# A change to a kernel

A Trainium2 kernel in raw Bass. Each change is traced through the code before it is run; then its result is given, and at the end why.

## The inputs

From the reference program:

~~~python
kernel_name = 'mk_xattn_ffn_d1_seqx_r2_c2380f'
_drawn_inputs = setup_inputs
def setup_inputs(seed: int=0):
    np.random.seed(seed)
    _w = jnp.asarray
    def _rec_inputs():
        import jax
        import jax.numpy as jnp
        _rk = jax.random.key(seed)
        x = -0.0003929 + 0.9999 * jax.random.normal(jax.random.fold_in(_rk, 1), (8, 512, 2048), jnp.float32)
        _lenS = 512 - jax.random.randint(jax.random.fold_in(_rk, 7), (8,), 0, max(1, 512 // 4) + 1, jnp.int32)
        _lenS2 = 512 - jax.random.randint(jax.random.fold_in(_rk, 8), (8,), 0, max(1, 512 // 4) + 1, jnp.int32)
        _ctx_4096P = jax.random.normal(jax.random.fold_in(_rk, 11), (8, 16, 2048), jnp.float32)
        _ctx_4096c = jax.random.dirichlet(jax.random.fold_in(_rk, 511), 0.3 * jnp.ones((16,), jnp.float32), (8, 512))
        _ctx_4096t = jnp.einsum('bsk,bkd->bsd', _ctx_4096c, _ctx_4096P)
        _ctx_4096t = _ctx_4096t * jax.lax.rsqrt(jnp.mean(jnp.square(_ctx_4096t)) + 1e-12) * 0.953939
        ctx_4096 = 2.81802e-05 + 1.00001 * (_ctx_4096t + 0.3 * jax.random.normal(jax.random.fold_in(_rk, 611), (8, 512, 2048), jnp.float32))
        return (x, ctx_4096)
    x, ctx_4096 = _rec_inputs()
    def _L0_xattn_setup():
        import jax, jax.numpy as jnp
        import numpy as np
        EMB_DIM = 256
        HEADS = 8
        key = jax.random.key(seed)
        kq, kk, kv = jax.random.split(key, 3)
        B, C, N = (8, EMB_DIM, 2048)
        q = jax.random.normal(kq, (B, C, N), dtype=jnp.float32)
        k = jax.random.normal(kk, (B, C, N), dtype=jnp.float32)
        v = jax.random.normal(kv, (B, C, N), dtype=jnp.float32)
        return {'q': q, 'k': k, 'v': v}
    _L0_xattn_all = _L0_xattn_setup()
    _L0_xattn_in = {k: v for k, v in _L0_xattn_all.items() if k in ()}
    del _L0_xattn_all
    def _L0_ffn_setup():
        import jax, jax.numpy as jnp
        import numpy as np
        LORA_SCALE = 16.0 / jnp.sqrt(16.0)
        TOP_K = 2
        key = jax.random.key(seed)
        k1, k2, k3, k4 = jax.random.split(key, 4)
        B_, S, D, O, E, R = (4, 1024, 2048, 2048, 4, 16)
        x = jax.random.normal(k1, (B_, S, D), dtype=jnp.float32)
        router_w = jax.random.normal(k2, (E, D), dtype=jnp.float32) * 0.02
        A = jax.random.normal(k3, (E, R, D), dtype=jnp.float32) * 0.02
        B = jax.random.normal(k4, (O,), dtype=jnp.float32)
        B = jax.random.normal(k4, (E, O, R), dtype=jnp.float32) * 0.02
        return {'x': x, 'router_w': router_w, 'A': A, 'B': B}
    _L0_ffn_all = _L0_ffn_setup()
    _L0_ffn_in = {k: v for k, v in _L0_ffn_all.items() if k in ('router_w', 'A', 'B')}
    del _L0_ffn_all
    return {'x': x, 'ctx_4096': ctx_4096, 'L0_ffn_router_w': _L0_ffn_in['router_w'], 'L0_ffn_A': _L0_ffn_in['A'], 'L0_ffn_B': _L0_ffn_in['B']}
def setup_inputs(seed=0):
    import zlib
    import numpy as np
    out = dict(_drawn_inputs(seed))
    spreads = {}
    factors = {}
    for name, (base, spread) in spreads.items():
        noise = np.random.default_rng([zlib.crc32(name.encode()), seed]).standard_normal(out[name].shape)
        drawn = base * np.exp(spread * noise) if base else spread * noise
        out[name] = jnp.asarray(drawn.astype(out[name].dtype))
    for name, factor in factors.items():
        out[name] = (out[name] * factor).astype(out[name].dtype)
    return out
~~~

## The kernel

This version passes the check below. Parts that the changes do not touch are left out, as marked.

~~~python
from contextlib import ExitStack
import concourse.bass as bass
from concourse import mybir
P = 128
ALU = mybir.AluOpType
ACT = mybir.ActivationFunctionType
AX = mybir.AxisListType
F32 = mybir.dt.float32
F32R = mybir.dt.float32r
BF16 = mybir.dt.bfloat16
EPS = 1e-5
LORA_SCALE = 4.0
G = 4
CH = 4
NCH = G * CH
DH = 64
E = 4
R = 16
ER = E * R
NQ = ER + E + 1
COL_SUM = ER + E
COL_SQ = 72
COL_BEATS = 74
COL_RANK = COL_BEATS + 2 * E * E
COL_GREC = COL_RANK + E
COL_GSCALE = COL_GREC + 2
COL_MID = COL_GSCALE + 2
VW = P + 2
C_IDENT = 0
C_ONES = P
C_ORDER = 2 * P
C_HALF = 2 * P + 2 * E * E
C_WIDTH = C_HALF + 2
def after(eng, sem, value):
    if value > 0:
        eng.wait_ge(sem, value)
def xattn_lora_moe_kernel(nc, x, xt, ctxt, wt, bt, consts, out):
    N = x.shape[-1]
    NT = x.shape[0] * x.shape[1] // P
    NP = NT // 2
    W = N // G
# ... lines 42 to 44 left out
    FIRST = -8
    LAST = 4 * (NT - 1) + 29
    with ExitStack() as stack:
        def sb(name, shape, dt=F32):
            return stack.enter_context(nc.sbuf_tensor(name, shape, dt))
        def bank(name, shape=(P, 512)):
            return stack.enter_context(nc.psum_tensor(name, list(shape), F32))
        def sem(name):
            return stack.enter_context(nc.semaphore(name))
        ctx_sb = sb("ctx_sb", [P, 4, NCH // 2, VW, 2])
        ek_sb = sb("ek_sb", [P, 2, NCH, P])
        x_sb = sb("x_sb", [P, 4, N])
        y_sb = sb("y_sb", [P, 8, NCH, P])
        attnT = sb("attnT", [P, 4, W])
        sq_a = sb("sq_a", [P, 2, H2])
        sq_b = sb("sq_b", [P, H2])
        sq_sum = sb("sq_sum", [P, 2, P])
        junk = sb("junk", [P, N], BF16)
        max_n = sb("max_n", [P, 2, P])
        kmax = sb("kmax", [P, 2])
        kmax_row = sb("kmax_row", [P, 2, P])
        kv_sb = sb("kv_sb", [P, 2, DH + 2])
        rden = sb("rden", [P, 2, CH])
        rz = sb("rz", [P, 2])
        x_sum = sb("x_sum", [P, 4])
        negmean1 = sb("negmean1", [P, 4])
        x_sq = sb("x_sq", [P, 4])
        var1e = sb("var1e", [P, 4])
        rstd1 = sb("rstd1", [P, 4])
        nbias1 = sb("nbias1", [P, 4])
        negmean2 = sb("negmean2", [P, 2])
        ex2 = sb("ex2", [P, 2])
# ... lines 77 to 94 left out
        ident = cst[:, C_IDENT:C_IDENT + P]
        ones = cst[:, C_ONES:C_ONES + P]
        order_mask = cst[:, C_ORDER:C_ORDER + 2 * E * E]
        minus_half = cst[:, C_HALF:C_HALF + 1]
        b_rows = sq_a[:].rearrange("p h n -> p (h n)")
        kv_ps = [bank("kv_ps0"), bank("kv_ps1")]
        raw_ps = [bank("raw_ps0", (P, 2, 256)), bank("raw_ps1", (P, 2, 256))]
        num_ps = bank("num_ps", (P, 2, 512))
        delta_ps = bank("delta_ps")
        turn_ps = bank("turn_ps")
        ctx_landed = [sem(f"ctx_landed{i}") for i in range(4)]
        x_landed = [sem(f"x_landed{i}") for i in range(4)]
        y_landed = [sem(f"y_landed{i}") for i in range(8)]
        out_stored = [sem(f"out_stored{i}") for i in range(8)]
        last_stored = sem("last_stored")
        cst_landed = sem("cst_landed")
        w_landed = sem("w_landed")
        b_landed = sem("b_landed")
        maxT_done = sem("maxT_done")
        kmaxT_done = sem("kmaxT_done")
        kv_done = sem("kv_done")
        num_done = sem("num_done")
        raw_done = sem("raw_done")
        sq_done = sem("sq_done")
        sq_halved = sem("sq_halved")
        sq_folded = sem("sq_folded")
        sq_summed = sem("sq_summed")
        midT_done = sem("midT_done")
        delta_done = sem("delta_done")
        w_summed = sem("w_summed")
        tables_loaded = sem("tables_loaded")
        row_made = sem("row_made")
        x_summed = sem("x_summed")
        x_squared = sem("x_squared")
        ek_made = sem("ek_made")
        q_made = sem("q_made")
        sq_made = sem("sq_made")
        kv_copied = sem("kv_copied")
        gexp_made = sem("gexp_made")
        hi_made = sem("hi_made")
        w_mean_made = sem("w_mean_made")
        b_hi_made = sem("b_hi_made")
        max_made = sem("max_made")
        kmax_made = sem("kmax_made")
        negmean1_made = sem("negmean1_made")
        var1e_made = sem("var1e_made")
        nbias1_made = sem("nbias1_made")
        rz_made = sem("rz_made")
        rden_made = sem("rden_made")
        attn_made = sem("attn_made")
        out_made = sem("out_made")
        b_lo_made = sem("b_lo_made")
        negmean2_made = sem("negmean2_made")
# ... lines 148 to 168 left out
        rstd2_made = sem("rstd2_made")
        def tile_at(q, offset):
            t, g = divmod(q - offset, 4)
            return (t, g) if 0 <= t < NT else (None, g)
        def pair_at(q, offset):
            p, r = divmod(q - 4 - offset, 8)
            return p if r == 0 and 0 <= p < NP else None
        def delta_at(q):
            p, i = divmod(q - 21, 8)
            return (p, i) if 0 <= p < NP else (None, i)
        def chunks(g):
            return slice(g * CH, (g + 1) * CH)
        def cols(g):
            return slice(g * W, (g + 1) * W)
        def pair_slots(p):
            return slice(2 * (p % 4), 2 * (p % 4) + 2)
        block = stack.enter_context(nc.Block())
        @block.sync
        def _(sp):
            PIECES = 2
            CP = NCH // 2 // PIECES
            XW = N // PIECES
            YC = NCH // PIECES
            def load_ctx(t, k):
                c = slice(k * CP, (k + 1) * CP)
                sp.dma_start(ctx_sb[:, t % 4, c, :, :].rearrange("p a c b -> p a (c b)"),
                             ctxt[t][:, c, :, :].rearrange("p a c b -> p a (c b)")).then_inc(ctx_landed[t % 4], 16)
            def load_x(t, k):
                c = slice(k * XW, (k + 1) * XW)
                sp.dma_start(x_sb[:, t % 4, c], x_rows[t * P:(t + 1) * P, c]).then_inc(x_landed[t % 4], 16)
            def load_y(t, k):
                c = slice(k * YC, (k + 1) * YC)
                sp.dma_start(y_sb[:, t % 8, c, :], xt[t][:, c, :]).then_inc(y_landed[t % 8], 16)
            def store(t, k):
                c = slice(k * YC, (k + 1) * YC)
                sp.dma_start(out[t, :, c, :].rearrange("p j c -> p (j c)"),
                             y_sb[:, t % 8, c, :].rearrange("p j c -> p (j c)")).then_inc(out_stored[t % 8], 16)
            def store_last(i):
                c = slice(2 * i, 2 * i + 2)
                sp.dma_start(out[NT - 2:NT, :, c, :].rearrange("t p j c -> p t (j c)"),
                             y_sb[:, pair_slots(NP - 1), c, :].rearrange("p t j c -> p t (j c)")
                             ).then_inc(last_stored, 16)
            def whole(load, t):
                for k in range(PIECES):
                    load(t, k)
            def quarters_done(q, offset):
                return min(q - offset + 1, 4 * NT)
            sp.dma_start(cst[:], consts).then_inc(cst_landed, 16)
            whole(load_ctx, 0)
            whole(load_x, 0)
            whole(load_ctx, 1)
            sp.dma_start(w_sb[:], wt).then_inc(w_landed, 16)
            whole(load_x, 1)
            whole(load_ctx, 2)
            whole(load_y, 0)
            sp.dma_start(b_rows, bt).then_inc(b_landed, 16)
            whole(load_y, 1)
            whole(load_x, 2)
            whole(load_ctx, 3)
            STEP = 4 // PIECES
            for q in range(0, 4 * NT + 28, STEP):
                last = q + STEP - 1
                p, r = divmod(q - 26, 8)
                if 0 <= p < NP - 1:
                    t, k = 2 * p + r // STEP % 2, r // (2 * STEP)
                    after(sp, raw_done, quarters_done(q - 1, 7))
                    sp.wait_ge(out_made, 8 * p + 8 // PIECES * (k + 1))
                    store(t, k)
                t, r = divmod(q + 10, 4)
                if 3 <= t < NT:
                    after(sp, num_done, 4 * (t - 4) + r + STEP)
                    load_x(t, r // STEP)
                t, r = divmod(q, 4)
                if 2 <= t < NT:
                    after(sp, raw_done, quarters_done(q, 7))
                    if t >= 8:
                        sp.wait_ge(out_stored[t % 8], 16 * PIECES * (t // 8))
                    load_y(t, r // STEP)
                t, r = divmod(q + 16, 4)
                if t < NT:
                    sp.wait_ge(kv_done, 4 * (t - 4) + r + STEP)
                    load_ctx(t, r // STEP)
            for i in range(8):
                sp.wait_ge(out_made, 8 * (NP - 1) + i + 1)
                store_last(i)
            for k in range(8):
                uses = len(range(k, NT - 2, 8))
                sp.wait_ge(out_stored[k], 16 * PIECES * uses)
            sp.wait_ge(last_stored, 16 * 8)
        @block.gpsimd
        def _(pool):
            def shift(t, g):
                if t is None:
                    return
                if g == 0:
                    pool.wait_ge(row_made, t + 1)
                after(pool, kv_done, 4 * (t - 2) + g + 1)
                pool.tensor_tensor(ek_sb[:, t % 2, chunks(g), :].rearrange("p (a b) c -> p a b c", b=2),
                                   ctx_sb[:, t % 4, 2 * g:2 * g + 2, 1:P + 1, :].rearrange("p a c b -> p a b c"),
                                   kmax_row[:, t % 2, :].unsqueeze(1).unsqueeze(1).to_broadcast([P, 2, 2, P]),
                                   ALU.subtract).then_inc(shifted, 1)
            def add_x(t, g):
                if t is None:
                    return
                if g == 0:
                    pool.wait_ge(y_landed[t % 8], 32 * (t // 8 + 1))
                pool.wait_ge(attn_made, 4 * t + g + 1)
                y = y_sb[:, t % 8, chunks(g), :].rearrange("p j c -> p (j c)")
                pool.tensor_tensor(y, attnT[:, g, :], y, ALU.add).then_inc(x1_made, 1)
            def root1(q):
                t, g = tile_at(q, 0)
                if t is None or g:
                    return
                i = t % 4
                pool.wait_ge(var1e_made, t + 1)
                pool.tensor_tensor(rstd1[:, i:i + 1], var1e[:, i:i + 1], minus_half, ALU.pow).then_inc(rstd1_made, 1)
            def root2(q):
                p = pair_at(q, 13)
                if p is None:
                    return
                pool.wait_ge(negmean2_made, p + 1)
                pool.tensor_tensor(mean_sq[:], negmean2[:], negmean2[:], ALU.mult).then_inc(mean_sq_made, 1)
                pool.wait_ge(ex2_made, p + 1)
                pool.wait_ge(mean_sq_made, p + 1)
                pool.tensor_tensor(var2e[:], ex2[:], mean_sq[:], ALU.subtract).then_inc(var2e_made, 1)
                pool.wait_ge(var2e_made, p + 1)
                pool.tensor_tensor(rstd2[:], var2e[:], minus_half.to_broadcast([P, 2]),
                                   ALU.pow).then_inc(rstd2_made, 1)
            pool.memset(kv_sb[:], 1.0).then_inc(kv_ones_made, 1)
            pool.wait_ge(cst_landed, 16)
            for q in range(FIRST, LAST + 1):
                root1(q)
# ... lines 301 to 304 left out
        def _(pe):
            def turn_max(q):
                t, g = tile_at(q, -4)
                if t is None or g:
                    return
                pe.wait_ge(max_made, 4 * t + 4)
                after(pe, row_made, t)
                pe.transpose(turn_ps[:, 0:P], max_n[:, t % 2, :], ident).then_inc(maxT_done, 1)
            def spread_kmax(q):
                t, g = tile_at(q, -3)
                if t is None or g:
                    return
                pe.wait_ge(kmax_made, t + 1)
                pe.transpose(turn_ps[:, P:2 * P], kmax[:, t % 2:t % 2 + 1].to_broadcast([P, P]),
                             ident).then_inc(kmaxT_done, 1)
            def kv(t, g):
                if t is None:
                    return
                if g == 0:
                    after(pe, kv_copied, t - 1)
                    after(pe, sq_summed, min(t - 2, NT))
                if g % 2 == 0:
                    pe.wait_ge(ek_made, 2 * t + g // 2 + 1)
                for j in range(g * CH, (g + 1) * CH):
                    for h in range(2):
                        d = slice(h * DH, (h + 1) * DH)
                        v = slice(h * (DH + 1), (h + 1) * (DH + 1))
                        mm = pe.matmul(kv_ps[t % 2][d, h:h + DH + 1], ek_sb[:, t % 2, j, d],
                                       ctx_sb[:, t % 4, j // 2, v, j % 2],
                                       start=(j == 0), stop=(j == NCH - 1), skip_group_check=True)
                mm.then_inc(kv_done, 1)
            def numerator(t, g):
                if t is None:
                    return
                if g == 0:
                    pe.wait_ge(kv_copied, t + 1)
                if g % 2 == 0:
                    pe.wait_ge(q_made, 2 * t + g // 2 + 1)
                after(pe, attn_made, 4 * t + g)
                for j in range(CH):
                    c = g * CH + j
                    for h in range(2):
                        d = slice(h * DH, (h + 1) * DH)
                        for half in range(2):
                            n = slice(half * DH, (half + 1) * DH)
                            mm = pe.matmul(num_ps[n, h, j * (DH + 1):(j + 1) * (DH + 1)],
                                           x_sb[d, t % 4, c * P + half * DH:c * P + (half + 1) * DH],
                                           kv_sb[d, t % 2, 0:DH + 1], start=True, stop=True, skip_group_check=True)
                mm.then_inc(num_done, 1)
            def project(t, g):
                if t is None:
                    return
                p, odd = divmod(t, 2)
                if g == 0:
                    after(pe, lo_made, p - 1)
                    if t == 0:
                        pe.wait_ge(w_centred, 1)
                pe.wait_ge(x1_made, 4 * t + g + 1)
                for j in range(g * CH, (g + 1) * CH):
                    for half in range(2):
                        c = slice(half * DH, (half + 1) * DH)
                        mm = pe.matmul(raw_ps[p % 2][c, odd, 0:NQ], y_sb[:, t % 8, j, c], w_sb[:, j, :],
                                       start=(odd == 0 and j == 0), stop=(j == NCH - 1), skip_group_check=True)
                mm.then_inc(raw_done, 1)
            def fold_squares(q):
                t, g = tile_at(q, 10)
                if t is None or g:
                    return
                pe.wait_ge(sq_halved, t + 1)
                after(pe, kv_copied, min(t + 2, NT))
                for k in range(2):
                    for s in range(4):
                        at = (4 * k + s) * P
                        mm = pe.matmul(kv_ps[(t + 1) % 2][32 * s:32 * s + 32, 2 * P:3 * P], ones[:, 0:32],
                                       sq_b[:, at:at + P], start=(k == 0), stop=(k == 1), skip_group_check=True)
                mm.then_inc(sq_folded, 1)
            def sum_squares(q):
                t, g = tile_at(q, 12)
                if t is None or g:
                    return
                p, odd = divmod(t, 2)
                pe.wait_ge(sq_summed, t + 1)
                pe.matmul(raw_ps[p % 2][:, odd, COL_SQ:COL_SQ + 2], sq_sum[:, t % 2, :], ones[:, 0:2],
                          start=False, stop=True, skip_group_check=True).then_inc(sq_done, 1)
            def turn_mid(q):
                p = pair_at(q, 15)
                if p is None:
                    return
                pe.wait_ge(mid_made, 2 * p + 2)
                for d in range(2):
                    pe.transpose(raw_ps[p % 2][:, d, COL_MID:COL_MID + P], mid[:, d, :], ident).then_inc(midT_done, 1)
            def delta(p, i):
                if p is None:
                    return
                if i == 0:
                    pe.wait_ge(lo_made, p + 1)
                    if p == 0:
                        pe.wait_ge(b_hi_made, 1)
                        pe.wait_ge(b_lo_made, 4)
                after(pe, out_made, 8 * p + i)
                for k in range(2):
                    j = 2 * i + k
                    to = delta_ps[:, k * 2 * P:(k + 1) * 2 * P]
                    pe.matmul(to, b_hi[:, j * P:(j + 1) * P], midT[:, p % 2, :], start=True, stop=False)
                    mm = pe.matmul(to, b_lo[:, j * P:(j + 1) * P], midT[:, p % 2, :], start=False, stop=True)
                mm.then_inc(delta_done, 1)
            def sum_w():
                pe.wait_ge(w_landed, 16)
                for j in range(NCH):
                    mm = pe.matmul(raw_ps[1][:, 0, 0:NQ], ones, w_sb[:, j, :], start=(j == 0), stop=(j == NCH - 1))
                mm.then_inc(w_summed, 1)
            pe.wait_ge(cst_landed, 16)
            for _ in range(40):
                pe.transpose(raw_ps[0][:, 0, 0:P], ident, ident)
            for q in range(FIRST, LAST + 1):
                delta(*delta_at(q))
                turn_max(q)
                spread_kmax(q)
                sum_squares(q)
                if q == 1:
                    sum_w()
                numerator(*tile_at(q, 5))
                kv(*tile_at(q, 0))
                project(*tile_at(q, 7))
                fold_squares(q)
                turn_mid(q)
        @block.scalar
        def _(act):
            def spread_row(t):
                if not 0 <= t < NT:
                    return
                act.wait_ge(kmaxT_done, t + 1)
                after(act, shifted, 4 * (t - 1))
                act.activation(kmax_row[:, t % 2, :], turn_ps[:, P:2 * P], ACT.Copy).then_inc(row_made, 1)
            def sum_x(t):
                if not 0 <= t < NT:
                    return
                act.wait_ge(x_landed[t % 4], 32 * (t // 4 + 1))
                after(act, x_squared, t)
                act.activation(junk[:], x_sb[:, t % 4, :], ACT.Copy,
                               accum_out=x_sum[:, t % 4:t % 4 + 1]).then_inc(x_summed, 1)
            def square_x(t):
                if not 0 <= t < NT:
                    return
                act.wait_ge(negmean1_made, t + 1)
                act.activation(junk[:], x_sb[:, t % 4, :], ACT.Square, bias=negmean1[:, t % 4:t % 4 + 1],
                               accum_out=x_sq[:, t % 4:t % 4 + 1]).then_inc(x_squared, 1)
            def keys(t, h):
                if not 0 <= t < NT:
                    return
                act.wait_ge(shifted, 4 * t + 2 * h + 2)
                k = ek_sb[:, t % 2, 8 * h:8 * h + 8, :].rearrange("p j c -> p (j c)")
                act.activation(k, k, ACT.Exp).then_inc(ek_made, 1)
            def queries(t, h):
                if not 0 <= t < NT:
                    return
                act.wait_ge(nbias1_made, t + 1)
                half = x_sb[:, t % 4, h * H2:(h + 1) * H2]
                act.activation(half, half, ACT.Exp, bias=nbias1[:, t % 4:t % 4 + 1],
                               scale=rstd1[:, t % 4:t % 4 + 1]).then_inc(q_made, 1)
            def square_x1(t, h):
                if not 0 <= t < NT:
                    return
                act.wait_ge(x1_made, 4 * t + 2 * h + 2)
                after(act, sq_folded, t if h else t - 1)
                if t == 0 and h == 0:
                    act.wait_ge(b_lo_made, 4)
                to = sq_b[:] if h else sq_a[:, t % 2, :]
                act.activation(to, y_sb[:, t % 8, 8 * h:8 * h + 8, :].rearrange("p j c -> p (j c)"),
                               ACT.Square).then_inc(sq_made, 1)
            def copy_kv(t):
                if not 0 <= t < NT:
                    return
                act.wait_ge(rz_made, 2 * t + 2)
                after(act, num_done, 4 * (t - 1))
                if t == 0:
                    act.wait_ge(kv_ones_made, 1)
                act.activation(kv_sb[:, t % 2, 0:DH], kv_ps[t % 2][:, 1:DH + 1], ACT.Copy,
                               scale=rz[:, t % 2:t % 2 + 1]).then_inc(kv_copied, 1)
            def copy_squares(t):
                if not 0 <= t < NT:
                    return
                act.wait_ge(sq_folded, t + 1)
                after(act, sq_done, t - 1)
                act.activation(sq_sum[:, t % 2, :], kv_ps[(t + 1) % 2][:, 2 * P:3 * P], ACT.Copy,
                               scale=1.0 / 32.0).then_inc(sq_summed, 1)
            def gate_exp(q):
                p = pair_at(q, 14)
                if p is None:
                    return
                act.wait_ge(rstd2_made, p + 1)
                act.wait_ge(below_made, p + 1)
                for d in range(2):
                    act.activation(gexp[:, d, :], below_max[:, d, :], ACT.Exp,
                                   scale=rstd2[:, d:d + 1]).then_inc(gexp_made, 1)
            def mid_high(q):
                p = pair_at(q, 16)
                if p is None:
                    return
                act.wait_ge(midT_done, 2 * p + 2)
                after(act, delta_done, 8 * (p - 1))
                act.activation(midT[:, p % 2, :].rearrange("p (d c) -> p d c", d=2),
                               raw_ps[p % 2][:, :, COL_MID:COL_MID + P], ACT.Copy).then_inc(hi_made, 1)
            act.wait_ge(cst_landed, 16)
            act.activation(junk[:, 0:P], ident, ACT.Exp).then_inc(tables_loaded, 1)
            act.wait_ge(tables_loaded, 1)
            for q in range(FIRST, LAST + 1):
                T, r = divmod(q, 4)
                if r == 0:
                    mid_high(q)
                    square_x1(T - 2, 0)
                    copy_kv(T - 1)
                    sum_x(T + 1)
                if r == 1:
                    spread_row(T + 1)
                    keys(T, 1)
                    square_x1(T - 2, 1)
                    queries(T - 1, 1)
                if r == 2:
                    gate_exp(q)
                    square_x(T + 1)
                if r == 3:
# ... lines 527 to 533 left out
                if q == 0:
                    act.wait_ge(b_landed, 16)
                    act.activation(b_hi[:], b_rows, ACT.Copy).then_inc(b_hi_made, 1)
        @block.vector
        def _(dve):
            def max_part(t, g):
                if t is None:
                    return
                if g == 0:
                    dve.wait_ge(ctx_landed[t % 4], 32 * (t // 4 + 1))
                    after(dve, maxT_done, t - 1)
                c = slice(g * 32, (g + 1) * 32)
                dve.tensor_reduce(max_n[:, t % 2, c], ctx_sb[:, t % 4, :, 1 + g * 32:33 + g * 32, :].rearrange("p a c b -> p c a b"), AX.XY,
                                  ALU.max).then_inc(max_made, 1)
            def max_whole(q):
                t, g = tile_at(q, -4)
                if t is None or g:
                    return
                dve.wait_ge(maxT_done, t + 1)
                after(dve, kmaxT_done, t - 1)
                dve.tensor_reduce(kmax[:, t % 2:t % 2 + 1], turn_ps[:, 0:P], AX.X, ALU.max).then_inc(kmax_made, 1)
            def ln1_mean(q):
                t, g = tile_at(q, -3)
                if t is None or g:
                    return
                dve.wait_ge(x_summed, t + 1)
                dve.tensor_scalar(negmean1[:, t % 4:t % 4 + 1], x_sum[:, t % 4:t % 4 + 1], -1.0 / N, None,
                                  ALU.mult).then_inc(negmean1_made, 1)
            def ln1_var(q):
                t, g = tile_at(q, -1)
                if t is None or g:
                    return
                dve.wait_ge(x_squared, t + 1)
                dve.tensor_scalar(var1e[:, t % 4:t % 4 + 1], x_sq[:, t % 4:t % 4 + 1], 1.0 / N, EPS, ALU.mult,
                                  ALU.add).then_inc(var1e_made, 1)
            def ln1_bias(q):
                t, g = tile_at(q, 1)
                if t is None or g:
                    return
                i = t % 4
                dve.wait_ge(rstd1_made, t + 1)
                dve.tensor_scalar(nbias1[:, i:i + 1], negmean1[:, i:i + 1], rstd1[:, i:i + 1], None,
                                  ALU.mult).then_inc(nbias1_made, 1)
            def halve_squares(q):
                t, g = tile_at(q, 10)
                if t is None or g:
                    return
                dve.wait_ge(sq_made, 2 * t + 2)
                dve.tensor_tensor(sq_b[:], sq_b[:], sq_a[:, t % 2, :], ALU.add).then_inc(sq_halved, 1)
            def kv_recip(q):
                t, g = tile_at(q, 4)
                if t is None or g:
                    return
                dve.wait_ge(kv_done, 4 * t + 4)
                after(dve, kv_copied, t - 1)
                for h in range(2):
                    d = slice(h * DH, (h + 1) * DH)
                    den = h * (DH + 1)
                    dve.reciprocal(rz[d, t % 2:t % 2 + 1], kv_ps[t % 2][d, den:den + 1]).then_inc(rz_made, 1)
            heads = num_ps[:, :, 0:4 * (DH + 1)].rearrange("p b (k w) -> p b k w", w=DH + 1)
            def normalise(t, g):
                if t is None:
                    return
                dve.wait_ge(num_done, 4 * t + g + 1)
                dve.reciprocal(rden[:], heads[:, :, :, DH]).then_inc(rden_made, 1)
                dve.wait_ge(rden_made, 4 * t + g + 1)
                after(dve, x1_made, 4 * (t - 1) + g + 1)
                dve.tensor_tensor(attnT[:, g, :].rearrange("p (k b d) -> p b k d", b=2, d=DH),
                                  heads[:, :, :, 0:DH], rden[:].unsqueeze(3).to_broadcast([P, 2, CH, DH]),
                                  ALU.mult).then_inc(attn_made, 1)
            def add_delta(p, i):
                if p is None:
                    return
                dve.wait_ge(delta_done, 8 * p + i + 1)
                y = y_sb[:, pair_slots(p), 2 * i:2 * i + 2, :]
                dve.tensor_tensor(y, delta_ps[:].rearrange("p (j t c) -> p t j c", j=2, t=2), y,
                                  ALU.add).then_inc(out_made, 1)
            def gate_centre(p):
                raw = raw_ps[p % 2]
                dve.wait_ge(raw_done, 8 * p + 8)
                dve.wait_ge(sq_done, 2 * p + 2)
                dve.tensor_scalar(negmean2[:], raw[:, :, COL_SUM], -1.0 / N, None, ALU.mult).then_inc(negmean2_made, 1)
                dve.tensor_scalar(ex2[:], raw[:, :, COL_SQ], 1.0 / N, EPS, ALU.mult, ALU.add).then_inc(ex2_made, 1)
            def gate_logits(p):
                lg = raw_ps[p % 2][:, :, ER:ER + E]
                dve.wait_ge(raw_done, 8 * p + 8)
                dve.tensor_copy(logits[:], lg).then_inc(logits_made, 1)
                dve.tensor_reduce(lmax[:], lg, AX.X, ALU.max).then_inc(lmax_made, 1)
            def gate_below(p):
                dve.wait_ge(lmax_made, p + 1)
                dve.tensor_tensor(below_max[:], raw_ps[p % 2][:, :, ER:ER + E],
                                  lmax[:].unsqueeze(2).to_broadcast([P, 2, E]), ALU.subtract).then_inc(below_made, 1)
            def centre_weights():
                dve.wait_ge(w_mean_made, 1)
                w = w_sb[:, :, 0:ER + E]
                dve.tensor_tensor(w, w, w_mean[:].unsqueeze(1).to_broadcast([P, NCH, ER + E]),
                                  ALU.subtract).then_inc(w_centred, 1)
            def beats(p):
                return raw_ps[p % 2][:, :, COL_BEATS:COL_BEATS + 2 * E * E].rearrange("p t (i j) -> p t i j", i=E)
            def gate_beats(p, part):
                dve.wait_ge(logits_made, p + 1)
                them = raw_ps[p % 2][:, :, ER:ER + E].unsqueeze(2).to_broadcast([P, 2, E, E])
                it = logits[:].unsqueeze(3).to_broadcast([P, 2, E, E])
                dve.tensor_tensor(beats(p)[:, :, :, part * E:(part + 1) * E], them, it,
                                  ALU.is_ge if part else ALU.is_gt).then_inc(beats_made, 1)
            def gate_mask(p):
                dve.wait_ge(beats_made, 2 * p + 2)
                dve.tensor_tensor(beats_m[:].rearrange("p t i j -> p t (i j)"),
                                  raw_ps[p % 2][:, :, COL_BEATS:COL_BEATS + 2 * E * E],
                                  order_mask.unsqueeze(1).to_broadcast([P, 2, 2 * E * E]),
                                  ALU.mult).then_inc(beats_masked, 1)
            def rank(p):
                return raw_ps[p % 2][:, :, COL_RANK:COL_RANK + E]
            def gate_rank(p):
                dve.wait_ge(beats_masked, p + 1)
                dve.tensor_reduce(rank(p), beats_m[:], AX.X, ALU.add).then_inc(rank_made, 1)
            def gate_select(p):
                dve.wait_ge(rank_made, p + 1)
                dve.wait_ge(gexp_made, 2 * p + 2)
                dve.scalar_tensor_tensor(out=gsel[:], in0=rank(p), scalar=2.0, in1=gexp[:], op0=ALU.is_lt,
                                         op1=ALU.mult).then_inc(gsel_made, 1)
            def gate_sum(p):
                dve.wait_ge(gsel_made, p + 1)
                dve.tensor_reduce(gsum[:], gsel[:], AX.X, ALU.add).then_inc(gsum_made, 1)
            def gate_scale(p):
                grec = raw_ps[p % 2][:, :, COL_GREC]
                gscale = raw_ps[p % 2][:, :, COL_GSCALE]
                dve.wait_ge(gsum_made, p + 1)
                dve.reciprocal(grec, gsum[:]).then_inc(grec_made, 1)
                dve.wait_ge(grec_made, p + 1)
                dve.scalar_tensor_tensor(out=gscale, in0=grec, scalar=LORA_SCALE, in1=rstd2[:], op0=ALU.mult,
                                         op1=ALU.mult).then_inc(gscale_made, 1)
                dve.wait_ge(gscale_made, p + 1)
                dve.tensor_tensor(gates[:], gscale.unsqueeze(2).to_broadcast([P, 2, E]), gsel[:],
                                  ALU.mult).then_inc(gates_made, 1)
            def gate_mid(p):
                dve.wait_ge(gates_made, p + 1)
                after(dve, midT_done, 2 * p)
                for d in range(2):
                    dve.tensor_tensor(
                        mid[:, d, :].rearrange("p (k e r) -> p k e r", k=2, e=E),
                        raw_ps[p % 2][:, d, 0:ER].rearrange("p (e r) -> p e r", e=E).unsqueeze(1)
                        .to_broadcast([P, 2, E, R]),
                        gates[:, d, :].unsqueeze(1).unsqueeze(3).to_broadcast([P, 2, E, R]),
                        ALU.mult).then_inc(mid_made, 1)
            def mid_low(q):
                p = pair_at(q, 16)
                if p is None:
                    return
                dve.wait_ge(hi_made, p + 1)
                rows = slice(ER, 2 * ER)
                low = midT[rows, p % 2, :].rearrange("p (d c) -> p d c", d=2)
                dve.tensor_tensor(low, raw_ps[p % 2][rows, :, COL_MID:COL_MID + P], low.bitcast(F32),
                                  ALU.subtract).then_inc(lo_made, 1)
            for q in range(FIRST, LAST + 1):
# ... lines 689 to 691 left out
                a, b, c = pair_at(q, 13), pair_at(q, 14), pair_at(q, 15)
                if b is not None:
                    gate_beats(b, 0)
                if c is not None:
                    gate_mid(c)
                max_part(*tile_at(q, -8))
                halve_squares(q)
                kv_recip(q)
                if a is not None:
                    gate_centre(a)
                if b is not None:
                    gate_beats(b, 1)
                    gate_mask(b)
                if not early:
                    max_whole(q)
                mid_low(q)
                add_delta(*delta_at(q))
                if a is not None:
                    gate_logits(a)
                if b is not None:
                    gate_rank(b)
                normalise(*tile_at(q, 5))
                if a is not None:
                    gate_below(a)
                if b is not None:
                    gate_select(b)
                    gate_sum(b)
                    gate_scale(b)
# ... lines 720 to 729 left out
_INS = ["x", "ctx_4096", "L0_ffn_router_w", "L0_ffn_A", "L0_ffn_B"]
# ... lines 731 to 734 left out
    def turned(a):
        return np.asarray(a).reshape(nt, P, NCH, P).transpose(0, 3, 2, 1)
# ... lines 737 to 753 left out
def kernel(**inputs):
# ... lines 755 to 761 left out
    for name, a in laid.items():
        a = np.ascontiguousarray(a)
        arrays[f"in_{name}_dram"] = a
        args.append(nc.dram_tensor(f"in_{name}_dram", a.shape, _mybir.dt.from_np(a.dtype), kind="ExternalInput").ap())
    shape = laid["xt"].shape
    args.append(nc.dram_tensor("out_0_dram", shape, _mybir.dt.float32, kind="ExternalOutput").ap())
# ... lines 768 to 772 left out
~~~

## The check

Each version is built for the chip and then run in the instruction-level simulator with its race detector on. The run must end, and the outputs must be finite and agree with the reference within bounds. A version can fail by a data race, a semaphore race, a deadlock, NaN or inf, wrong values, a read of memory that it has not written, or a refusal by the build. The simulator fills memory that was never written with NaN and refuses most reads of bytes that still belong to an earlier tile.

## Change 1, to the kernel above

~~~diff
--- before.py
+++ after.py
@@ -66,6 +66,8 @@
         kv_sb = sb("kv_sb", [P, 2, DH + 2])
         rden = sb("rden", [P, 2, CH])
         rz = sb("rz", [P, 2])
+        bn_parts = sb("bn_parts", [P, 4, G, 6])
+        bn_out = sb("bn_out", [P, 4, 2])
         x_sum = sb("x_sum", [P, 4])
         negmean1 = sb("negmean1", [P, 4])
         x_sq = sb("x_sq", [P, 4])
@@ -100,8 +102,8 @@
         kv_ps = [bank("kv_ps0"), bank("kv_ps1")]
         raw_ps = [bank("raw_ps0", (P, 2, 256)), bank("raw_ps1", (P, 2, 256))]
         num_ps = bank("num_ps", (P, 2, 512))
-        delta_ps = bank("delta_ps")
-        turn_ps = bank("turn_ps")
+        delta_ps = [bank("delta_ps0"), bank("delta_ps1")]
+        max_ps = num_ps[:, 0, 3 * P:4 * P]
         ctx_landed = [sem(f"ctx_landed{i}") for i in range(4)]
         x_landed = [sem(f"x_landed{i}") for i in range(4)]
         y_landed = [sem(f"y_landed{i}") for i in range(8)]
@@ -116,7 +118,6 @@
         num_done = sem("num_done")
         raw_done = sem("raw_done")
         sq_done = sem("sq_done")
-        sq_halved = sem("sq_halved")
         sq_folded = sem("sq_folded")
         sq_summed = sem("sq_summed")
         midT_done = sem("midT_done")
@@ -136,6 +137,8 @@
         b_hi_made = sem("b_hi_made")
         max_made = sem("max_made")
         kmax_made = sem("kmax_made")
+        bn_parts_made = sem("bn_parts_made")
+        bn_made = sem("bn_made")
         negmean1_made = sem("negmean1_made")
         var1e_made = sem("var1e_made")
         nbias1_made = sem("nbias1_made")
@@ -226,28 +229,37 @@
             whole(load_x, 2)
             whole(load_ctx, 3)
             STEP = 4 // PIECES
+            ctx_piece = x_piece = xt_piece = out_piece = (cst_landed, 16)
             for q in range(0, 4 * NT + 28, STEP):
                 last = q + STEP - 1
-                p, r = divmod(q - 26, 8)
+                p, r = divmod(q - 24, 8)
                 if 0 <= p < NP - 1:
                     t, k = 2 * p + r // STEP % 2, r // (2 * STEP)
                     after(sp, raw_done, quarters_done(q - 1, 7))
                     sp.wait_ge(out_made, 8 * p + 8 // PIECES * (k + 1))
+                    after(sp, *xt_piece)
                     store(t, k)
+                    out_piece = (out_stored[t % 8], 32 * (t // 8) + 16 * (k + 1))
                 t, r = divmod(q + 10, 4)
                 if 3 <= t < NT:
                     after(sp, num_done, 4 * (t - 4) + r + STEP)
+                    after(sp, *ctx_piece)
                     load_x(t, r // STEP)
+                    x_piece = (x_landed[t % 4], 32 * (t // 4) + 16 * (r // STEP + 1))
                 t, r = divmod(q, 4)
                 if 2 <= t < NT:
                     after(sp, raw_done, quarters_done(q, 7))
                     if t >= 8:
                         sp.wait_ge(out_stored[t % 8], 16 * PIECES * (t // 8))
+                    after(sp, *out_piece)
                     load_y(t, r // STEP)
+                    xt_piece = (y_landed[t % 8], 32 * (t // 8) + 16 * (r // STEP + 1))
                 t, r = divmod(q + 16, 4)
                 if t < NT:
                     sp.wait_ge(kv_done, 4 * (t - 4) + r + STEP)
+                    after(sp, *x_piece)
                     load_ctx(t, r // STEP)
+                    ctx_piece = (ctx_landed[t % 4], 32 * (t // 4) + 16 * (r // STEP + 1))
             for i in range(8):
                 sp.wait_ge(out_made, 8 * (NP - 1) + i + 1)
                 store_last(i)
@@ -308,14 +320,15 @@
                 if t is None or g:
                     return
                 pe.wait_ge(max_made, 4 * t + 4)
-                after(pe, row_made, t)
-                pe.transpose(turn_ps[:, 0:P], max_n[:, t % 2, :], ident).then_inc(maxT_done, 1)
+                after(pe, attn_made, 4 * (t - 3) + 3)
+                pe.transpose(max_ps, max_n[:, t % 2, :], ident).then_inc(maxT_done, 1)
             def spread_kmax(q):
                 t, g = tile_at(q, -3)
                 if t is None or g:
                     return
                 pe.wait_ge(kmax_made, t + 1)
-                pe.transpose(turn_ps[:, P:2 * P], kmax[:, t % 2:t % 2 + 1].to_broadcast([P, P]),
+                after(pe, kv_copied, t - 1)
+                pe.transpose(kv_ps[t % 2][:, P:2 * P], kmax[:, t % 2:t % 2 + 1].to_broadcast([P, P]),
                              ident).then_inc(kmaxT_done, 1)
             def kv(t, g):
                 if t is None:
@@ -338,6 +351,7 @@
                     return
                 if g == 0:
                     pe.wait_ge(kv_copied, t + 1)
+                    pe.wait_ge(kmax_made, min(t + 3, NT))
                 if g % 2 == 0:
                     pe.wait_ge(q_made, 2 * t + g // 2 + 1)
                 after(pe, attn_made, 4 * t + g)
@@ -370,13 +384,15 @@
                 t, g = tile_at(q, 10)
                 if t is None or g:
                     return
-                pe.wait_ge(sq_halved, t + 1)
+                pe.wait_ge(sq_made, 2 * t + 2)
                 after(pe, kv_copied, min(t + 2, NT))
-                for k in range(2):
+                after(pe, row_made, min(t + 4, NT))
+                for k in range(NCH // 4):
                     for s in range(4):
-                        at = (4 * k + s) * P
+                        sq = sq_b if k >= 2 else sq_a[:, t % 2, :]
+                        at = (4 * k + s) % 8 * P
                         mm = pe.matmul(kv_ps[(t + 1) % 2][32 * s:32 * s + 32, 2 * P:3 * P], ones[:, 0:32],
-                                       sq_b[:, at:at + P], start=(k == 0), stop=(k == 1), skip_group_check=True)
+                                       sq[:, at:at + P], start=(k == 0), stop=(k == 3), skip_group_check=True)
                 mm.then_inc(sq_folded, 1)
             def sum_squares(q):
                 t, g = tile_at(q, 12)
@@ -401,10 +417,10 @@
                     if p == 0:
                         pe.wait_ge(b_hi_made, 1)
                         pe.wait_ge(b_lo_made, 4)
-                after(pe, out_made, 8 * p + i)
+                after(pe, out_made, 8 * p + i - 1)
                 for k in range(2):
                     j = 2 * i + k
-                    to = delta_ps[:, k * 2 * P:(k + 1) * 2 * P]
+                    to = delta_ps[i % 2][:, k * 2 * P:(k + 1) * 2 * P]
                     pe.matmul(to, b_hi[:, j * P:(j + 1) * P], midT[:, p % 2, :], start=True, stop=False)
                     mm = pe.matmul(to, b_lo[:, j * P:(j + 1) * P], midT[:, p % 2, :], start=False, stop=True)
                 mm.then_inc(delta_done, 1)
@@ -419,11 +435,11 @@
             for q in range(FIRST, LAST + 1):
                 delta(*delta_at(q))
                 turn_max(q)
-                spread_kmax(q)
                 sum_squares(q)
                 if q == 1:
                     sum_w()
                 numerator(*tile_at(q, 5))
+                spread_kmax(q)
                 kv(*tile_at(q, 0))
                 project(*tile_at(q, 7))
                 fold_squares(q)
@@ -435,18 +451,18 @@
                     return
                 act.wait_ge(kmaxT_done, t + 1)
                 after(act, shifted, 4 * (t - 1))
-                act.activation(kmax_row[:, t % 2, :], turn_ps[:, P:2 * P], ACT.Copy).then_inc(row_made, 1)
+                act.activation(kmax_row[:, t % 2, :], kv_ps[t % 2][:, P:2 * P], ACT.Copy).then_inc(row_made, 1)
             def sum_x(t):
-                if not 0 <= t < NT:
+                if not 0 <= t < NT or t % 2 == 0:
                     return
                 act.wait_ge(x_landed[t % 4], 32 * (t // 4 + 1))
-                after(act, x_squared, t)
+                after(act, x_squared, t // 2)
                 act.activation(junk[:], x_sb[:, t % 4, :], ACT.Copy,
                                accum_out=x_sum[:, t % 4:t % 4 + 1]).then_inc(x_summed, 1)
             def square_x(t):
-                if not 0 <= t < NT:
-                    return
-                act.wait_ge(negmean1_made, t + 1)
+                if not 0 <= t < NT or t % 2 == 0:
+                    return
+                act.wait_ge(negmean1_made, t // 2 + 1)
                 act.activation(junk[:], x_sb[:, t % 4, :], ACT.Square, bias=negmean1[:, t % 4:t % 4 + 1],
                                accum_out=x_sq[:, t % 4:t % 4 + 1]).then_inc(x_squared, 1)
             def keys(t, h):
@@ -516,8 +532,8 @@
                     copy_kv(T - 1)
                     sum_x(T + 1)
                 if r == 1:
+                    keys(T, 1)
                     spread_row(T + 1)
-                    keys(T, 1)
                     square_x1(T - 2, 1)
                     queries(T - 1, 1)
                 if r == 2:
@@ -550,36 +566,48 @@
                 if t is None or g:
                     return
                 dve.wait_ge(maxT_done, t + 1)
+                after(dve, num_done, 4 * (t - 3) + 4)
                 after(dve, kmaxT_done, t - 1)
-                dve.tensor_reduce(kmax[:, t % 2:t % 2 + 1], turn_ps[:, 0:P], AX.X, ALU.max).then_inc(kmax_made, 1)
+                dve.tensor_reduce(kmax[:, t % 2:t % 2 + 1], max_ps, AX.X, ALU.max).then_inc(kmax_made, 1)
+            def bn_part(t, g):
+                if t is None or t % 2:
+                    return
+                if g == 0:
+                    dve.wait_ge(x_landed[t % 4], 32 * (t // 4 + 1))
+                dve.bn_stats(bn_parts[:, t % 4, g, :], x_sb[:, t % 4, cols(g)]).then_inc(bn_parts_made, 1)
             def ln1_mean(q):
                 t, g = tile_at(q, -3)
-                if t is None or g:
-                    return
-                dve.wait_ge(x_summed, t + 1)
+                if t is None or g or t % 2 == 0:
+                    return
+                dve.wait_ge(x_summed, t // 2 + 1)
                 dve.tensor_scalar(negmean1[:, t % 4:t % 4 + 1], x_sum[:, t % 4:t % 4 + 1], -1.0 / N, None,
                                   ALU.mult).then_inc(negmean1_made, 1)
             def ln1_var(q):
                 t, g = tile_at(q, -1)
                 if t is None or g:
                     return
-                dve.wait_ge(x_squared, t + 1)
-                dve.tensor_scalar(var1e[:, t % 4:t % 4 + 1], x_sq[:, t % 4:t % 4 + 1], 1.0 / N, EPS, ALU.mult,
-                                  ALU.add).then_inc(var1e_made, 1)
+                i = t % 4
+                if t % 2:
+                    dve.wait_ge(x_squared, t // 2 + 1)
+                    dve.tensor_scalar(var1e[:, i:i + 1], x_sq[:, i:i + 1], 1.0 / N, EPS, ALU.mult,
+                                      ALU.add).then_inc(var1e_made, 1)
+                else:
+                    dve.wait_ge(bn_parts_made, 2 * t + 4)
+                    dve.bn_aggr(bn_out[:, i, :], bn_parts[:, i, :, :].rearrange("p g s -> p (g s)")).then_inc(bn_made, 1)
+                    dve.wait_ge(bn_made, t // 2 + 1)
+                    dve.tensor_scalar(var1e[:, i:i + 1], bn_out[:, i, 1:2], EPS, None, ALU.add).then_inc(var1e_made, 1)
             def ln1_bias(q):
                 t, g = tile_at(q, 1)
                 if t is None or g:
                     return
                 i = t % 4
                 dve.wait_ge(rstd1_made, t + 1)
-                dve.tensor_scalar(nbias1[:, i:i + 1], negmean1[:, i:i + 1], rstd1[:, i:i + 1], None,
-                                  ALU.mult).then_inc(nbias1_made, 1)
-            def halve_squares(q):
-                t, g = tile_at(q, 10)
-                if t is None or g:
-                    return
-                dve.wait_ge(sq_made, 2 * t + 2)
-                dve.tensor_tensor(sq_b[:], sq_b[:], sq_a[:, t % 2, :], ALU.add).then_inc(sq_halved, 1)
+                if t % 2:
+                    dve.tensor_scalar(nbias1[:, i:i + 1], negmean1[:, i:i + 1], rstd1[:, i:i + 1], None,
+                                      ALU.mult).then_inc(nbias1_made, 1)
+                else:
+                    dve.tensor_scalar(nbias1[:, i:i + 1], bn_out[:, i, 0:1], rstd1[:, i:i + 1], -1.0, ALU.mult,
+                                      ALU.mult).then_inc(nbias1_made, 1)
             def kv_recip(q):
                 t, g = tile_at(q, 4)
                 if t is None or g:
@@ -606,7 +634,7 @@
                     return
                 dve.wait_ge(delta_done, 8 * p + i + 1)
                 y = y_sb[:, pair_slots(p), 2 * i:2 * i + 2, :]
-                dve.tensor_tensor(y, delta_ps[:].rearrange("p (j t c) -> p t j c", j=2, t=2), y,
+                dve.tensor_tensor(y, delta_ps[i % 2][:].rearrange("p (j t c) -> p t j c", j=2, t=2), y,
                                   ALU.add).then_inc(out_made, 1)
             def gate_centre(p):
                 raw = raw_ps[p % 2]
@@ -695,21 +723,21 @@
                 if c is not None:
                     gate_mid(c)
                 max_part(*tile_at(q, -8))
-                halve_squares(q)
                 kv_recip(q)
                 if a is not None:
                     gate_centre(a)
                 if b is not None:
                     gate_beats(b, 1)
                     gate_mask(b)
-                if not early:
-                    max_whole(q)
                 mid_low(q)
+                bn_part(*tile_at(q, -5))
                 add_delta(*delta_at(q))
                 if a is not None:
                     gate_logits(a)
                 if b is not None:
                     gate_rank(b)
+                if not early:
+                    max_whole(q)
                 normalise(*tile_at(q, 5))
                 if a is not None:
                     gate_below(a)
~~~

### Trace

1. The diff, hunk by hunk.
- New SBUF `bn_parts` [P,4,G,6] and `bn_out` [P,4,2]: 384 + 32 bytes per partition.
- PSUM: `delta_ps` becomes two banks, `turn_ps` goes, `max_ps` is columns 384:512 of the first bank of `num_ps`.
- Semaphores: `sq_halved` out; `bn_parts_made`, `bn_made` in.
- Sync queue: each load or store in the loop also waits on an earlier piece; store offset 26 becomes 24.
- PE: `turn_max` writes `max_ps`; `spread_kmax` writes `kv_ps[t % 2][:, P:2P]` and moves after `numerator`; `numerator` waits `kmax_made`; `fold_squares` makes 16 matmuls from `sq_a` and `sq_b`; `delta` alternates banks.
- ACT: `spread_row` reads `kv_ps`; `sum_x`, `square_x` for odd t only; `keys` before `spread_row`.
- DVE: `max_whole` moves late; `bn_part`, `bn_aggr` for even t; `halve_squares` goes; `add_delta` alternates banks.

2. PSUM space. kv 2, raw 2, `num_ps` (P,2,512) F32 is 4 KiB = 2 banks, delta 2. The total is 8 banks, as before (2+2+2+1+1). It fits exactly.

3. `max_ps` against the numerator. The numerator writes columns j*65 to 260 of each `num_ps` bank. `max_ps` is 384:512, disjoint bytes, same bank. PE and DVE must not meet in that bank. `turn_max(t)` runs at q=4t-4; in PE order the previous numerator is q=4t-5, offset 5, index 4t-10 = 4(t-3)+2, tile t-3, g=2. DVE's `normalise` reads of that quarter end at `attn_made` 4(t-3)+3. The wait is exactly that. Closed by `after(pe, attn_made, 4 * (t - 3) + 3)`.

4. `max_whole(t)` at DVE reading bank 0 against PE numerators. At q=4t-4 PE issues after turn_max the numerator 4(t-3)+3 (g=3, tile t-3). DVE waits `num_done` 4(t-3)+4, so that quarter is done. The next numerator, q=4t-3, tile t-2, g=0, waits `kmax_made` min((t-2)+3, NT) = t+1: done with max_whole(t). Is the wait satisfiable? max_whole(t) needs num_done of quarter 4t-9, issued before. For t=0: numerator tile 0 waits kmax_made 3, max_whole(2) at q=4, with num_done 4(-1)+4=0. Numerator 0 is at q=5. Good. When t=3: max_whole(3), q=8, waits num_done 4; quarter 3 of tile 0 is q=8, before `max_whole` in need. That numerator waits attn_made 3, from normalise at q=7. Good.

5. The line `early` is partly hidden (lines 689-691): `if not early: max_whole(q)`; for early q it presumably runs at the top. An early max_whole has num_done wait nonpositive for t<=2, or q where t=3 would need num_done 4 while normalise of q=7 precedes. No cycle even then, since quarter 3 needs only attn_made 3. Does normalise at q=8 need max_whole first? No.

6. Is the transpose's start flag a risk for open groups in num_ps? Numerator matmuls are all start=True, stop=True, so no partial sum is held. The transpose clears bits only. Closed by `start=True, stop=True`.

7. `spread_kmax(t)` writes `kv_ps[t%2][:, 128:256]` at q=4t-3, after numerator and before kv(q). A transpose clears the bits of bank kv_ps[t%2] on all quadrants. Is a kv group open there? At q=4t-3, kv processes quarter 4t-3, tile t-1, g=1, in bank (t-1)%2. The group of tile t-2 in bank t%2 ended at q=4t-5. No open group. `kv(t)` starts at 4t, later. Its readers: kv_recip(t-2) and copy_kv(t-2) on that bank; `after(pe, kv_copied, t - 1)` means copies 0..t-2 done; rz precedes copy. Good. Another reader of bank t%2: `copy_squares(u)` with (u+1)%2==t%2, u odd-relative. fold_squares(u) at q=4u+10 writes bank (u+1)%2. For bank t%2: u=t-3 at q=4t-2, u=t-5 at q=4t-10. copy_squares(t-5) reads the bank on ACT; must be done before spread_kmax(t) at q=4t-3. PE's sum_squares(t-5) at q=4(t-5)+12=4t-8 waits sq_summed t-4, i.e. copy of t-5 done. Ordered in PE program order. Good.

8. `spread_row(t)` on ACT reads kv_ps[t%2] cols 128:256. PE writes to that bank next: fold_squares(t-3) at q=4t-2, waits `row_made` min(t-3+4,NT)=t+1: spread_row(t) done. Good. kv(t) at 4t needs ek_made, which needs shifted, which waits row_made t+1. Good. For the last: fold(u) for u with u+3>=NT waits row_made NT: fine. kv(t) with sq_summed min(t-2,NT): copy_squares(t-3) done; reads bank (t-2)%2 = t%2. Good.
 DVE and ACT in the same bank: spread_row(t) reads bank t%2 after kmaxT_done; kv_recip(t-2) was before kv_copied t-1. kv_recip(t-1) reads the other bank. copy_squares and copy are ACT itself. Good.

9. Deadlock around spread_kmax(t): PE q=4t-3 waits kv_copied t-1, i.e. copy_kv(t-2), ACT at T-1=t-2, q=4t-4. It waits rz 2(t-2)+2, kv_recip(t-2) at q=4t-4, DVE, needing kv_done from q=4t-5; and num_done 4(t-3), issued at q=4t-8. Good. ACT q=4t-4 r=0 first does mid_high, square_x1(t-3,0), waiting x1_made 4(t-3)+2: add_x of quarters up to 1 of tile t-3 needs attn_made, normalise at q=4t-12+1+5=4t-6. Good. sq_folded t-4: fold(t-5), q=4t-10. Good.
 fold_squares(t-3) at PE q=4t-2 waits row_made t+1: spread_row(T+1) with T=t-1, r=1, q=4t-3. Before it on ACT: `keys(T,1)` with T=t-1, waits shifted 4(t-1)+4. Those shifts (Pool) of tile t-1 need row_made t and kv_done 4(t-3)+g+1. Pool's call positions are hidden (301-304). Spread_row(t) waits shifted 4(t-1), which is tile t-2's all; keys(t-1,1) waits tile t-1's all 4 shifts. Shift(t-1,3) needs kv_done 4(t-3)+4, done by q=4t-9. Even so Pool order matters: keys(T,1) at r=1 existed already, and kv(t-1) g=2 at q=4t-2 needs it. Previously spread_row preceded; now the ACT waits for shift only, independent of spread_row(t). Fine unless Pool's order before shift (t-1,3) includes something needing later PE. PE at q=4t-3 is past; PE's kv at g=1 needs only ek_made first half. Fold at q=4t-2 comes after kv g=2, which already needs keys(t-1,1). Fine.
 First trip: T=-1, r=1, q=-3: spread_row(0), keys(-1) returns. Good.

10. fold(t-3) in the same trip: `sq_made` 2(t-3)+2: square_x1(T-2,1) with T=t-1 gives t-3 at r=1 q=4t-3, after spread_row. It waits sq_folded t-3 for h=1: fold(t-4), PE q=4t-6. Good. kv_copied min(t-1,NT): copy_kv(t-2). Good: kv_copied for bank (t'+1)%2 where t'=t-3: bank t%2, tile t-2's copy done. And kv_recip bank: fine.
 Numbering: sq_a[:, t%2] overwritten by square_x1(t,0), guarded by sq_folded t-1: fold(t-2) done. Formerly halve read; now fold reads sq_a and sq_b directly. sq_b guarded by sq_folded t: fold(t-1) done. Good.

11. Fold indices: k 0..3, s 0..3, (4k+s)%8*P: k=0: 0..3, k=1: 4..7 of sq_a; k=2: 0..3, k=3: 4..7 of sq_b. All 16 chunks. Slices of 128 in H2=N/2=1024 (unseen, consistent). Partition group s sums chunks; sum_squares sums over partitions: sq_sum scaled 1/32 because 32 duplicated rows. Same. Start flag: start=(k==0) per quadrant s; each clears only its quadrant in the bank. The row data at 128:256 there is already consumed. kv bank group open in that bank? fold(u) at q=4u+10 = tile position: kv running tile (4u+10)//4 = u+2, bank u%2; fold bank (u+1)%2. No clash. Dtypes: `sq_a` and `sq_b` are F32 in the printed head; with ones as before.

12. `b_rows` aliases `sq_a`. square_x1(0,0) waits b_lo_made 4. Unchanged. sq_a is read by the PE only after writing.

13. The bn path. bn_part(t,g) at q=4t-5+g, even t; waits x_landed[t%4] 32*(t//4+1). Reads x_sb cols(g), 512 elements. x_sb next overwritten by queries in place: ACT waits nbias1_made t+1, which follows on DVE the rstd1 from var1e after bn_made. Each bn_part increments bn_parts_made by 1. At ln1_var(t), q=4t-1: parts at 4t-5..4t-2 are done. Count: (t/2+1)*4 = 2t+4. Match. For t=0 parts are at q=-5..-2, FIRST=-8. Good. bn_made wait t//2+1: match. bn_aggr output mean, variance population; var+EPS. The input view "p (g s)" [P,24], 4 groups of 6. bn_stats of 512 yields six values (count/mean/M2 for even and odd); the Trainium skill does not say a limit. Whether 512 is the limit is met exactly at W = 2048/4 = 512.
 nbias: -(mean)*rstd. Right sign.

14. WAR on bn_out[:, i]: i=t%4, rewritten at t+4, DVE order: ln1_bias(t) q=4t+1 reads; bn_aggr(t+4) at 4t+15. The read is of the same engine, far earlier, and its nbias1_made is waited transitively through queries/x_landed reload: x_landed for t+4 needs num_done. bn_parts likewise: bn_part(t+4) waits x_landed from a load gated by num_done of tile t, gated by q_made, by nbias1. Closed.
 The x_sb read by bn_part against load of t+4 is closed the same way. Partial landings are covered by value 32 (two pieces).

15. Odd path counts. sum_x(t) odd: x_squared wait t//2: square_x of t-2 done. x_summed t//2+1, negmean1_made t//2+1, x_squared t//2+1. All match. var1e_made and nbias1_made still rise once per tile, in order. junk is written by sum_x, then square_x waits negmean1 which waits x_summed; good. rstd1 wait t+1 good. Pool's `root1` waits var1e_made t+1.
 x_landed[t%4] semaphores: t=0 even waited by DVE; ACT queries(0) are ordered through nbias. But PE/ACT read x after that. Race-wise transitive.

16. delta ping-pong. Chunk index 8p+i writes bank i%2; needs add_delta of 8p+i-2, i.e. out_made 8p+i-1. Match; i=0: bank 0, previous i=6 is out_made 8p-1. `delta` uses start=True on each k region in one bank: k=0 closes before k=1 starts. DVE reads the other bank. midT hazard: mid_high waits delta_done 8(p-1). Fine.
 y_sb in add_delta: reads after project? Projects of pair p are before lo_made. Same.

17. Sync queue, storing offset 24. p,r=divmod(q-24,8): q=24: p=0,r=0, t=0,k=0; waits raw_done quarters_done(23,7)=min(17,..), out_made 4. delta 0,i at q=21+i: out_made 4 at q=24. raw_done 17 = project at q=23. Then load_y waits at q=24: raw_done quarters_done(24,7)=18, tile 6. Tile 8 load at q=32: waits out_stored[0] 16*2*1=32. Stores of tile 0: r//2%2==0: r=0 (k=0) and r=4 (k=1): q=24, 28. Both before 32. Tile 1: r=2,6: q=26, 30; load at q=36. Fine. Waits: out_made for k=1 needs 8, q=28: delta i=7 at q=28. r=4: out_made 8 at DVE q=28. Does engine progress to q=28 need later SP loads? At SP q=28 pending are load_x((q+10)//4=9), load_ctx tile 11 and load_y tile 7. Engines at q=28 need: max_part tile (28+8)/4=9, loaded at SP q=20,22. bn_part tile (28+5)//4=8 g=1, loaded at SP q=22,24; sum_x(T+1=8) even, fine, tile 9 at engine q=32. add_x tile around (28-5)/4=5..6. y tile 6 loaded at q=24. Engine q=28 needs x tile 8 only, SP q=22,24. At SP q=24 the store comes first, waits out_made 4 = DVE q=24, add_delta. On DVE q=24 precedes bn_part: q=24 ↔ index 29, tile 7 g=1. Even test: tile 7 odd, skip. DVE q=23: tile 7 also. Tile 8 g=0 is q=27. At SP q=26: store needs out_made 4, fine. x tile 8 second piece is at SP q=24 (q+10=34,r=2), behind the store wait out_made 4 (DVE q=24). DVE needs it at q=27. Fine.
 General store wait at q=8p+24 needs DVE q=8p+24; at 8p+28 needs DVE 8p+28. At SP q=8p+28 behind the store: load_x tile (8p+38)//4 = 2p+9, odd, r=2, second half. ACT sum_x(2p+9) at ACT q=4(2p+8)=8p+32. DVE by 8p+28 needs ln1 of tile (q+3)/4 = ≤2p+7. Fine. First piece of 2p+9 at 8p+26. ctx tile (8p+44)//4=2p+11, max_part(2p+9) at q 8p+28. Fine. y 2p+7; add_x 2p+7 needed at q=8p+33. Good.

18. New chained waits: ctx_piece etc. name increments. Initially `(cst_landed,16)`. x_piece value 32*(t//4)+16*(k+1). x_landed[t%4] for tile t: prior uses t//4, each 32. Both pieces of one tile can be in flight together on one semaphore: waiting for 16 of the first piece with the second in flight is a shared-semaphore hazard. Is the second issued before that wait? After load_x(t,0) at q, x_piece waited before load_ctx in same q. So the second load_x comes after. For t<3 initial loads are whole; the pieces waited are from the loop only. load_ctx(t,0) then ctx_piece waited before the next load_x; if load_x runs in the next iteration, before load_ctx's second. First loop: load_x starts when q+10>=12, q=2, t=3. At q=0: load_ctx(4,0), ctx_piece=(ctx_landed[0],48). q=2: load_x(3,0) waits ctx 48; good; then load_ctx(4,1) after x_piece. Tail: load_x ends when q+10>=4NT; ctx ends earlier, q+16. Fine.
 xt_piece: load_y(t,0) waited only before a store. Before stores (q<24) load_y pieces 0 and 1 of t are issued without waits on xt_piece. At q=24 store waits xt_piece = last load_y at q=22: tile 5, r=2, value 32, so both pieces counted: full. From then: store at q=24, out_piece = (out_stored[0], 16); load_y(6,0) waits it; xt_piece=(y_landed[6],16); q=26 store waits it before load_y(6,1). Good. y_landed[t%8] at t=8 value 32*1+16. Good.
 out_piece for store(t,k): out_stored[t%8] 32*(t//8)+16(k+1). Stores k=0 for t at 8p+24, k=1 at +28. Waited before load_y in between, so the second is later. Beyond load_y's end: load_y while q<4NT; stores until 8(NP-2)+24+6 = 4NT+14. After q≥4NT no wait on out_piece, except final totals. Store k=0 and k=1 of one tile both in flight: only the final full-count wait. Good. xt_piece stays at the last load, satisfied.

19. Deadlock from chaining: a DMA once issued completes, so such waits always end. The last xt_piece value 32*(t//8)+32 correct.

20. Removed waits. `halve_squares` had DVE wait sq_made; project reads y, add_delta overwrites y. Does add_delta's write of y wait for ACT's square_x1 read? Path: add_delta ← delta_done ← lo_made(p) ← hi_made ← midT_done ← mid ← rstd2 ← ex2 ← sq_done 2p+2 ← sum_squares ← sq_summed ← fold ← sq_made 2t+2. Intact.
 `row_made` wait on turn_max: was for the shared bank; gone with it. max_n reuse: max_part waits maxT_done t-1, unchanged. kmax reuse: kmaxT_done t-1. maxT_done(t) is read by DVE then; max_ps reuse by turn_max(t+1): attn_made 4(t-2)+3; normalise at q=4t-8+2+5=4t-1 on DVE, after max_whole(t) at 4t-4. In-order completion of DVE is covered also by numerator's kmax_made wait before quarter 4(t-2). Good.

21. Warm-up and sum_w: sum_w writes raw_ps[1], unchanged. `delta` skip-group checks: kv_ps with transposes at [:,P:2P] lacks skip_group_check, as does max_ps in num_ps. Previously turn_mid transposed in raw_ps likewise, where groups lived beside, with stop seen. Spread_kmax finds its bank's groups stopped (kv tile t-2 j=15, stop=True).
 Numerator against fold etc.: banks differ.
 Zero-initialised bank 1 of `num_ps` is not touched by max_ps.

22. normalise(t,g) and PE turn_max: turn_max waits attn_made up to quarter 4(t-3)+2; DVE's normalise of 4(t-3)+3 at q=4t-4 waits num_done 4t-8, issued after turn_max in PE order, so no overlap. If t is past the end, no turn_max. Numerator wait min(t+3,NT) for the last: kmax_made NT reached. For early tiles t=0 turn_max(0..2): attn_made waits nonpositive or 4*0-1... t=2: 4(-1)+3=-1. Good. max_whole(1) against turn_max(2) at PE q=4: does anything order PE's write of max_ps for tile 1 after DVE's read of tile 0? turn_max(1), q=0: waits max_made 8, attn none. max_part(1,3) is at DVE q=-1 (4-8+3). max_whole(0) at DVE q=-4, before it in DVE order. If `early` max_whole runs at its q, it precedes max_part of q=-1. The max_made increment at 8 comes after max_whole(0) on a strict FIFO queue. Also PE's spread_kmax(0) at q=-3 waited kmax_made 1, which closes it explicitly before q=0; likewise spread_kmax(1) at q=1 for turn_max(2). Closed.

23. Weighing. The riskiest accesses are DVE's read of `max_ps` in the numerator's bank, closed by `kmax_made, min(t + 3, NT)` and `num_done, 4 * (t - 3) + 4`, and the ACT row read in `kv_ps`, closed by `after(pe, row_made, min(t + 4, NT))`. Hidden remains the position of Pool's calls and `early`. Nothing traced leads to a fault; the forecast is that the version passes.

Verdict before the run: it passes the check (chance of passing: 86 in 100).

### Result

The version passed the check.

## Why change 1 passed

A near version failed with a data race:

~~~text
PsumBankConflict: PSUM bank conflict (core 0): DVE READ(kv_ps0) and the earlier PE WRITE(kv_ps0) both use PSUM bank 0, partitions 0-31, and nothing orders them: the earlier instruction is PE instruction #93 and engine DVE is only synchronized with PE instructions through #92.
Prior Instruction I-1759 :  PE Matmult wait:S[row_made]>=2 out=[dt.float32@kv_ps0_set+128:[[512, 128], [1, 128]]] in=[dt.float32@cst_set:[[290, 128], [1, 128]], dt.float32@max_n_set:[[256, 128], [1, 128]]] start_tensor_calc=True stop_tensor_calc=True is_transpose=True tile_size=(128, 128) tile_position=(0, 0)  update:S[maxT_done]++1
[cut]
~~~

From that version to this one (the hunks that bear on the fault; 6 others are left out):

~~~diff
--- before.py
+++ after.py
@@ -104,6 +104,5 @@
         num_ps = bank("num_ps", (P, 2, 512))
         delta_ps = [bank("delta_ps0"), bank("delta_ps1")]
-        MAX_T = slice(P, 2 * P)
-        KMAX_T = slice(3 * P, 4 * P)
+        max_ps = num_ps[:, 0, 3 * P:4 * P]
         ctx_landed = [sem(f"ctx_landed{i}") for i in range(4)]
         x_landed = [sem(f"x_landed{i}") for i in range(4)]
@@ -322,6 +321,6 @@
                     return
                 pe.wait_ge(max_made, 4 * t + 4)
-                after(pe, row_made, t)
-                pe.transpose(kv_ps[t % 2][:, MAX_T], max_n[:, t % 2, :], ident).then_inc(maxT_done, 1)
+                after(pe, attn_made, 4 * (t - 3) + 3)
+                pe.transpose(max_ps, max_n[:, t % 2, :], ident).then_inc(maxT_done, 1)
             def spread_kmax(q):
                 t, g = tile_at(q, -3)
@@ -329,5 +328,6 @@
                     return
                 pe.wait_ge(kmax_made, t + 1)
-                pe.transpose(kv_ps[t % 2][:, KMAX_T], kmax[:, t % 2:t % 2 + 1].to_broadcast([P, P]),
+                after(pe, kv_copied, t - 1)
+                pe.transpose(kv_ps[t % 2][:, P:2 * P], kmax[:, t % 2:t % 2 + 1].to_broadcast([P, P]),
                              ident).then_inc(kmaxT_done, 1)
             def kv(t, g):
@@ -352,4 +352,5 @@
                 if g == 0:
                     pe.wait_ge(kv_copied, t + 1)
+                    pe.wait_ge(kmax_made, min(t + 3, NT))
                 if g % 2 == 0:
                     pe.wait_ge(q_made, 2 * t + g // 2 + 1)
@@ -565,6 +567,7 @@
                     return
                 dve.wait_ge(maxT_done, t + 1)
+                after(dve, num_done, 4 * (t - 3) + 4)
                 after(dve, kmaxT_done, t - 1)
-                dve.tensor_reduce(kmax[:, t % 2:t % 2 + 1], kv_ps[t % 2][:, MAX_T], AX.X, ALU.max).then_inc(kmax_made, 1)
+                dve.tensor_reduce(kmax[:, t % 2:t % 2 + 1], max_ps, AX.X, ALU.max).then_inc(kmax_made, 1)
             def bn_part(t, g):
                 if t is None or t % 2:
~~~

The easiest place to break is a transpose sharing a PSUM bank with data DVE still reads. In the near version `turn_max` wrote `kv_ps[t % 2][:, MAX_T]` behind `max_made` and `after(pe, row_made, t)`, neither of which covers DVE's reads of the kv bank for tile t-2. The message's I-1759 waits `row_made>=2` and writes `kv_ps0`, so it is `turn_max(2)`. It comes straight after the last kv matmuls of tile 0, and DVE is ordered only through the instruction before it. The DVE read is likely `kv_recip(0)`, which waits `kv_done` 4; nothing made PE wait for that read.

Here that transpose goes to `max_ps` in a `num_ps` bank. `after(pe, attn_made, 4 * (t - 3) + 3)` puts it after DVE's earlier `normalise` reads. `num_done, 4 * (t - 3) + 4` holds `max_whole` until the following numerator has finished. `kmax_made, min(t + 3, NT)` keeps tile t's first numerator off the bank until `max_whole(t + 2)` is done.

`spread_kmax` still writes the kv bank, but now waits `after(pe, kv_copied, t - 1)`. `copy_kv` waits `rz_made`, so the `kv_recip` reads of that bank are over too.

The rule is the PSUM page's: two engines must not access one bank and quadrant together, even at different columns. The checker's message enforces it.

The trace in hindsight. The forecast was right. Steps 3, 4, 7 and 22 decided it, and their indices recount: `turn_max(t)` at q=4t-4 follows numerator quarter 4t-10, and the next tile's numerator waits `kmax_made` t+1. False, without effect: step 21, "Zero-initialised bank 1 of `num_ps`"; no printed line initialises that bank, and numerator matmuls write it with `start=True`. If step 17's "On DVE q=24 precedes bn_part" means that `add_delta` runs first, the printed loop has the reverse, `bn_part` before `add_delta`; also without effect, since tile 7 is odd and is skipped. Step 5 and the Pool order in step 9 rested on left-out lines. Step 13 left open whether 512 elements suit `bn_stats`; the pass settles that for the build and simulator, and likewise the missing group flags on the moved transposes. Chip behaviour: not run.

To carry over. When a PE write moves into a PSUM bank that another engine reads at other columns, check that PE waits for that engine's last read of the bank before it, and that the new reader is ordered with each later PE write there: finished before it or, as `max_whole` does with `num_done` here, waiting for it.
